# A change to a kernel

A Trainium2 kernel in raw Bass for eight cores. Each change is traced through the code before it is run; then its result is given, and at the end why.

## The inputs

From the reference program:

~~~python
kernel_name = 'mk_recurrent_d1_jaxref_2048_569d60'
~~~

The reference program's inputs, by name, type and shape, before any split over the cores:

~~~text
L0_attn_x: float32 [4, 2048, 2048]
L0_attn_mask: float32 [2, 1, 2048, 2048]
L0_attn_freqs_cos: float32 [16, 32]
L0_attn_freqs_sin: float32 [16, 32]
L0_attn_w_cq: float32 [2048, 1536]
L0_attn_q_norm_w: float32 [1536]
L0_attn_w_dq_nope: float32 [1536, 2048]
L0_attn_w_dq_rope: float32 [1536, 1024]
L0_attn_w_ckv: float32 [2048, 512]
L0_attn_kv_norm_w: float32 [512]
L0_attn_w_dk_nope: float32 [512, 2048]
L0_attn_w_dv: float32 [512, 2048]
L0_attn_w_k_rope: float32 [2048, 64]
L0_attn_w_proj: float32 [2048, 2048]
L0_ffn_W1: float32 [8192, 2048]
L0_ffn_W2: float32 [2048, 8192]
~~~

## The kernel

This version passes the check below. Parts that the changes do not touch are left out, as marked.

~~~python
import numpy as np
import concourse.bass as bass
import concourse.mybir as mybir
from concourse.bass_utils import run_bass_kernel_spmd
F32 = mybir.dt.float32
BF16 = mybir.dt.bfloat16
AF = mybir.ActivationFunctionType
ALU = mybir.AluOpType
AX = mybir.AxisListType
B, S, D = 4, 2048, 2048
H, D_NOPE, D_ROPE, D_V = 16, 128, 64, 128
R_Q, R_KV = 1536, 512
D_FF = 8192
EPS = 1e-5
D_QK = D_NOPE + D_ROPE
V_SCALE = float(np.float32(1.0) / np.sqrt(np.float32(H * D_V)))
QMAX, QMIN = 32767.0, -32768.0
MAGIC = 12582912.0
NEG = -1.0e30
OWN = [[0, 3, 4, 7, 8, 11, 12, 15],
       [1, 2, 5, 6, 9, 10, 13, 14]]
def build_program():
    nc = bass.Bass("TRN2", target_bir_lowering=False)
    x_d = nc.dram_tensor("xall", [S, D], F32, kind="ExternalInput")
    cst_d = nc.dram_tensor("consts", [128, 676], F32, kind="ExternalInput")
    w_ckv_d = nc.dram_tensor("wckv", [128, 4 * 2048], F32, kind="ExternalInput")
    w_kr_d = nc.dram_tensor("wkr", [128, 16 * 128], F32, kind="ExternalInput")
    w_cq_d = nc.dram_tensor("wcq", [12, 128, 2048], F32, kind="ExternalInput")
    w_dq_d = nc.dram_tensor("wdq", [24, 128, 1536], F32, kind="ExternalInput")
    w_dk_d = nc.dram_tensor("wdk", [H, 128, 512], F32, kind="ExternalInput")
    w_dv_d = nc.dram_tensor("wdv", [H, 128, 512], F32, kind="ExternalInput")
    w_pr_d = nc.dram_tensor("wpr", [4, 16, 128, 512], F32, kind="ExternalInput")
    w1_d = nc.dram_tensor("w1", [64, 128, 2048], F32, kind="ExternalInput")
    w2_d = nc.dram_tensor("w2", [64, 128, 2048], F32, kind="ExternalInput")
    out_d = nc.dram_tensor("out", [8 * 128, D], F32, kind="ExternalOutput")
    nkv_d = nc.dram_tensor("nkvD", [2, 4, 128, S], BF16)
    kr_d = nc.dram_tensor("krD", [2, 128, S], BF16)
    q_d = nc.dram_tensor("qD", [2, H, 128, 1024], BF16)
    qr_d = nc.dram_tensor("qrD", [H, 128, 1024], BF16)
    g_d = nc.dram_tensor("gD", [8, 4, 128, 512], F32)
    o_d = nc.dram_tensor("oD", [2, H, 128, 1024], BF16)
    heap = nc.alloc_sbuf_tensor("heap", [128, 53120], F32)
    heapb = heap[:, :].bitcast(BF16)
    banks = [nc.alloc_psum_tensor("pb%d" % i, [128, 512], F32) for i in range(8)]
    def f(c0, n, p0=0, p1=128):
        return heap[p0:p1, c0:c0 + n]
    def b(c0, n, p0=0, p1=128):
        return heapb[p0:p1, c0:c0 + n]
    C_IN = 0
    ident, ones = f(0, 128), f(128, 128)
    gq, gkv = (lambda m: f(640 + m, 1)), (lambda m: f(652 + m, 1))
    cos_t, sin_t = f(656, 8), f(664, 8)
    eps_c, epsq_c, magic_c = f(672, 1), f(673, 1), f(674, 1)
    identb = b(2 * 680, 128)
    maskb = b(2 * 744, 384)
    r2_t, r2_tmp = f(936, 8), f(1136, 8)
    r2 = lambda p: f(936 + p, 1)
    st_bn = lambda u, c: f(944 + 40 * (u % 2) + 6 * c, 6)
    st_bn4 = lambda u: f(944 + 40 * (u % 2), 24)
    st_mv = lambda u, k, n=1: f(944 + 40 * (u % 2) + 24 + k, n)
    st_u = lambda u: f(944 + 40 * (u % 2) + 26, 1)
    st_mr = lambda u: f(944 + 40 * (u % 2) + 27, 1)
    mx_t = lambda u, c, n=1: f(1040 + 16 * (u % 2) + c, n)
    nm_t = lambda u: f(1040 + 16 * (u % 2) + 4, 1)
    den_t = lambda u, c, n=1: f(1040 + 16 * (u % 2) + 5 + c, n)
    rc_t = lambda u: f(1040 + 16 * (u % 2) + 9, 1)
    XN, Z = 1152, 17536
    def xn(lo, kc, c0, n):
        return b(2 * XN + 16384 * lo + 1024 * kc + c0, n)
    def xt(g, lo, kc, n=256):
        return b(2 * Z + 8192 * (g % 2) + 4096 * lo + 256 * kc, n)
    x_t = lambda u, c0=0, n=2048: f(Z + 8192 + 2048 * (u % 2) + c0, n)
    xn_t = lambda u, c0=0, n=2048: f(Z + 12288 + 2048 * (u % 2) + c0, n)
    ckv_w = lambda lo, mc, kc, n=128: b(2 * (Z + 16384) + 8192 * lo + 2048 * mc + 128 * kc, n)
    kr_w = lambda lo, kc, n=128: b(2 * (Z + 24576) + 2048 * lo + 128 * kc, n)
    nkvf = lambda g, c0=0, n=1024: f(Z + 26624 + 1024 * (g % 2) + c0, n)
    sq_t = lambda c0, n: f(Z + 28672 + c0, n)
    ssum_t, rk_t = f(Z + 29696, 256), f(Z + 29952, 256)
    nk_st = lambda lo: b(2 * (Z + 30208) + 1024 * lo, 1024)
    kr_st = lambda lo: b(2 * (Z + 31232) + 256 * lo, 256)
    wf_a = lambda k, n: f(Z + 31488 + 1024 * (k % 2), n)
    nq = lambda lo, mc, c0, n: b(2 * Z + 12288 * lo + 1024 * mc + c0, n)
    cq_w = lambda lo, mc, kc, n=128: b(2 * (Z + (33536, 12288)[mc % 2]) + 2048 * lo + 128 * kc, n)
    sqt = lambda n2: f(Z + 14336 + 512 * (n2 % 2), 512)
    sqacc = lambda hf: f(Z + 15360 + 512 * hf, 512)
    rqb = lambda hf: f(Z + 29696 + 512 * hf, 512)
    dq_w = lambda lo, t, kc, n=128: b(2 * (Z + 16384 + 1536 * (t % 3)) + 1536 * lo + 128 * kc, n)
    qf_t = lambda n3, p0=0, p1=128: f(Z + 20992 + 512 * (n3 % 2), 512, p0, p1)
    qn_st = lambda k, lo, c0, n: b(2 * (Z + 22016 + 1024 * k) + 1024 * lo + c0, n)
    qr_st = lambda k, c0, n, p0=0, p1=128: b(2 * (Z + 24064) + 1024 * k + c0, n, p0, p1)
    w1_t = lambda c, kc, n=128: b(2 * (Z + 25088) + 2048 * (c % 4) + 128 * kc, n)
    w2_t = lambda q, kc, n=512: b(2 * (Z + 12288) + 2048 * (q % 4) + 512 * kc, n)
    acc_t = lambda tt, nt: f(Z + 2048 * tt + (0 if tt < 6 else 4096) + 512 * nt, 512)
    a_t = lambda c, lo, c0, n: b(2 * (Z + (20480, 29184)[(c // 4) % 2] + 1024 * (c % 4)) + 1024 * lo + c0, n)
    rb_t = lambda i: f(Z + 33280 + 512 * (i % 4), 512)
# ... lines 96 to 109 left out
    PW = [17408 + 512 * i for i in range(6)] + [33280 + 512 * i for i in range(4)] + \
        [25088 + 512 * i for i in range(8)] + [20480 + 512 * i for i in range(8)]
    pr_w = lambda n, lo, c0=0, w=512: b(2 * (Z + PW[n % 26]) + 512 * lo + c0, w)
    o_t = lambda h, lo, c0, n: b(2 * (XN + 1024 * h if h < 8 else Z + 1024 * h) + 1024 * lo + c0, n)
    gt = lambda o: f(XN + 8192 + 512 * (o % 4), 512)
    xr = lambda o: f(XN + 10240 + 512 * (o % 4), 512)
    y_t = lambda o: f(XN + 13312 + 512 * (o % 4), 512)
    def sem(name):
        return nc.alloc_semaphore(name="s_" + name)
    def sems(names):
        return [sem(n) for n in names.split()]
    cst_ld, cb_done, r2_done = sems("cst_ld cb_done r2_done")
    wf_ld = sems("wf_ld0 wf_ld1")
    wh_ld = sems("wh_ld0 wh_ld1 wh_ld2 wh_ld3")
    wsub = sem("wsub")
    x_ld = sems("x_ld0 x_ld1")
    bn_d, agg_d, sq_d, rec_d, mr_d, xn_d, tp, thi, tlo = sems("bn agg sqrt rec mr xn tp thi tlo")
    c_mm, c_cp, c_sq, ssa, ssb, ss_mm, rkq, rkr, nkn, nk_hi, nk_lo, kr_hi, kr_lo = \
        sems("c_mm c_cp c_sq ssa ssb ss_mm rkq rkr nkn nk_hi nk_lo kr_hi kr_lo")
    nk_out, kr_out = sems("nk_out kr_out")
    q_mm, q_hi, q_sq, q_lo, q_ac, rq_mm, rqq, rqr = sems("q_mm q_hi q_sq q_lo q_ac rq_mm rqq rqr")
    d_mm, qf_cp, d_hi, d_lo = sems("d_mm qf_cp d_hi d_lo")
    qn_out = sems("qn_out0 qn_out1")
    qr_out = sem("qr_out")
    w1_ld, w2_ld = sems("w1_ld0 w1_ld1 w1_ld2 w1_ld3"), sems("w2_ld0 w2_ld1 w2_ld2 w2_ld3")
    f1_mm, t_d, r1_d, r2_d, ge_d, a_hi, a_lo, f2_mm, acc_d, si_d, g_out = \
        sems("f1_mm t_d r1_d r2_d ge_d a_hi a_lo f2_mm acc_d si_d g_out")
    nkv_ld = sem("nkv_ld")
    q_ld = sems("q_ld0 q_ld1")
    kv_mm, kv_hi, kv_lo = sems("kv_mm kv_hi kv_lo")
    s_mm, mx_d, nm_d, e_d, den_d, rc_d, p_hi, p_lo = sems("s_mm mx_d nm_d e_d den_d rc_d p_hi p_lo")
    tr = [sems("trA0 trA1"), sems("trB0 trB1")]
    pv_mm, o_hi, o_lo = sems("pv_mm o_hi o_lo")
    o_out = sems("o_out0 o_out1")
    o_ld = [sem("o_ld%d" % h) for h in range(H)]
    pr_kc, p_mm, ym_d, yx_d = sems("pr_kc p_mm ym_d yx_d")
    gx_ld, y_out = sems("gx_ld0 gx_ld1 gx_ld2 gx_ld3"), sems("y_out0 y_out1 y_out2 y_out3")
    WJ = []
    for mc in range(4):
        for hf in range(2):
            c0 = 2048 * mc + 1024 * hf
            WJ.append((w_ckv_d[:, c0:c0 + 1024], wf_a(len(WJ), 1024),
                       ckv_w(0, mc, 8 * hf, 1024), ckv_w(1, mc, 8 * hf, 1024)))
    for hf in range(2):
        WJ.append((w_kr_d[:, 1024 * hf:1024 * (hf + 1)], wf_a(len(WJ), 1024),
                   kr_w(0, 8 * hf, 1024), kr_w(1, 8 * hf, 1024)))
    J_CQ = len(WJ)
    for mc in range(12):
        for hf in range(2):
            WJ.append((w_cq_d[mc][:, 1024 * hf:1024 * (hf + 1)], wf_a(len(WJ), 1024),
                       cq_w(0, mc, 8 * hf, 1024), cq_w(1, mc, 8 * hf, 1024)))
    J_DQ = len(WJ)
    for t in range(24):
        for hf in range(2):
            WJ.append((w_dq_d[t][:, 768 * hf:768 * (hf + 1)], wf_a(len(WJ), 768),
                       dq_w(0, t, 6 * hf, 768), dq_w(1, t, 6 * hf, 768)))
    J_KV = len(WJ)
    for h in range(H):
        WJ.append((w_dk_d[h], wf_b(len(WJ)), dk_w(h, 0, 0, 512), dk_w(h, 1, 0, 512)))
        WJ.append((w_dv_d[h], wf_b(len(WJ)), dv_w(h, 0, 0, 512), dv_w(h, 1, 0, 512)))
    J_PR = len(WJ)
    for n in range(64):
        WJ.append((w_pr_d[n // 16, n % 16], wf_b(len(WJ)), pr_w(n, 0), pr_w(n, 1)))
    def wload(e, k):
        if k >= 2:
            e.wait_ge(wsub, k - 1)
        e.dma_start(out=WJ[k][1], in_=WJ[k][0]).then_inc(wf_ld[k % 2], 16)
    def wcast(e, k):
        e.dma_start(out=WJ[k][2], in_=WJ[k][0]).then_inc(wh_ld[k % 4], 16)
    def wlow(e, k):
        e.wait_ge(wf_ld[k % 2], 16 * (k // 2 + 1))
        e.wait_ge(wh_ld[k % 4], 16 * (k // 4 + 1))
        e.tensor_tensor(WJ[k][3], WJ[k][1], WJ[k][2], ALU.subtract).then_inc(wsub, 1)
    CH, CHUNKS, CH_PREV = [], [], []
    bank_user = {}
    for h in range(H):
        for i in range(8):
            w = 128 * (i + 1)
            if i < 4:
                parts = [(4 + i % 2, w, 0, 0), (6 + i % 2, w, 1024, w)]
            else:
                parts = [(4, 512, 0, 0), (5, w - 512, 512, 512),
                         (6, 512, 1024, w), (7, w - 512, 1536, w + 512)]
            CH.append(len(CHUNKS))
            for part in parts:
                CH_PREV.append(bank_user.get(part[0], -1))
                bank_user[part[0]] = len(CHUNKS)
                CHUNKS.append(part)
    CH.append(len(CHUNKS))
    def kv_items(h, i):
        if i < 2:
            return [(False, h, 2 * i + j, 4 + 8 * h + 2 * i + j) for j in range(2)]
        if i >= 4 and h + 1 < H:
            return [(True, h + 1, i - 4, 4 + 8 * h + i)]
        return []
    K0 = [(True, 0, j, j) for j in range(4)]
    def pv_steps(h, i):
        if i in (2, 3) and h:
            return [(h - 1, 1, i - 2)]
        if i == 6:
            return [(h, 0, 0), (h, 0, 1)]
        return []
    def pv_end(h, g):
        return 2 * h + g + 1
    def piece_done(e, n):
        if n % 16 < 15:
            e.wait_ge(pr_kc, 15 * (n // 16) + n % 16 + 1)
        else:
            e.wait_ge(p_mm, 8 * (n // 16 + 1))
    def c_bank_free(e, n):
        g, m = n // 5, n % 5
        if m < 4:
            e.wait_ge(c_cp, 4 * g + m + 1)
        else:
            e.wait_ge(kr_lo, g + 1)
    def sync_prog(e):
        e.dma_start(out=f(C_IN, 676), in_=cst_d[:, :]).then_inc(cst_ld, 16)
        def x_load(u):
            if u >= 2:
                e.wait_ge(xn_d, u - 1)
            e.dma_start(out=x_t(u), in_=x_d[128 * u:128 * (u + 1), :]).then_inc(x_ld[u % 2], 16)
        x_load(0)
        wload(e, 0)
        wload(e, 1)
        x_load(1)
        for u in range(2, 16):
            if u < 7:
                wload(e, 2 * u - 2)
                wload(e, 2 * u - 1)
            x_load(u)
        for k in range(J_CQ + 2, J_KV):
            wload(e, k)
        e.wait_ge(f1_mm, 128)
        e.wait_ge(nk_out, 32 * 8)
        e.wait_ge(kr_out, 32 * 8)
        for lo in range(2):
            for kc in range(4):
                e.dma_start(out=nkv(lo, kc, 0, 2048), in_=nkv_d[lo, kc]).then_inc(nkv_ld, 16)
        for lo in range(2):
            e.dma_start(out=krr(lo, 0, 2048), in_=kr_d[lo]).then_inc(nkv_ld, 16)
        def q_load(h):
            if h >= 2:
                e.wait_ge(s_mm, CH[8 * (h - 1)])
            ld = q_ld[h % 2]
            for lo in range(2):
                e.dma_start(out=q_t(h, lo, 0, 1024), in_=q_d[lo, h]).then_inc(ld, 16)
            e.dma_start(out=qr_t(h, 0, 1024), in_=qr_d[h]).then_inc(ld, 16)
# ... lines 257 to 259 left out
        for k in range(J_KV, J_KV + 2):
            wload(e, k)
        q_load(0)
        q_load(1)
# ... lines 264 to 266 left out
        for k in range(J_KV + 2, J_KV + 4):
            wload(e, k)
        e.wait_ge(g_out, 16 * 32)
        for h in range(H):
            for i in range(8):
                u = 8 * h + i
                w = 128 * (i + 1)
                grp, q0 = i // 4, 128 * (i % 4)
                pt = ptb if grp else pta
                ld = tr[grp][i % 2]
                if h and i % 4 == 0:
# ... lines 278 to 292 left out
        for h in range(H):
# ... lines 294 to 297 left out
            if h == 15:
                for n in range(15, 18):
                    wload(e, J_PR + n)
            e.wait_ge(o_out[0], 32 * (h + 1))
            e.wait_ge(o_out[1], 32 * (h + 1))
            for lo in range(2):
                e.dma_start(out=o_t(h, lo, 0, 1024), in_=o_d[lo, h]).then_inc(o_ld[h], 16)
            if h < 15:
                wload(e, J_PR + h)
        e.wait_ge(s_mm, CH[-1])
        def gx_load(o):
            nt, tt = o // 8, o % 8
            if o >= 4:
                e.wait_ge(yx_d, o - 3)
            e.dma_start(out=gt(o), in_=g_d[tt, nt]).then_inc(gx_ld[o % 4], 16)
            e.dma_start(out=xr(o), in_=x_d[128 * tt:128 * (tt + 1), 512 * nt:512 * (nt + 1)]).then_inc(gx_ld[o % 4], 16)
        for n in range(18, 26):
            wload(e, J_PR + n)
        for o in range(4):
            gx_load(o)
        for nt in range(4):
            for n in range(26 + 16 * nt, min(64, 26 + 16 * (nt + 1))):
                wload(e, J_PR + n)
            for tt in range(8):
                o = 8 * nt + tt
                e.wait_ge(yx_d, o + 1)
                e.dma_start(out=out_d[128 * tt:128 * (tt + 1), 512 * nt:512 * (nt + 1)],
                            in_=y_t(o)).then_inc(y_out[o % 4], 16)
                if o + 4 < 32:
                    gx_load(o + 4)
        for j in range(4):
            e.wait_ge(y_out[j], 16 * 8)
    def gpsimd_prog(e):
        wcast(e, 0)
        wcast(e, 1)
        for k in range(2, J_CQ):
            wcast(e, k)
            wlow(e, k - 2)
        def a1_store(g):
            e.wait_ge(nk_hi, g + 1)
            e.dma_start(out=nkv_d[0][:, :, 256 * g:256 * (g + 1)].rearrange("m p t -> p m t"),
                        in_=nk_st(0).rearrange("p (m t) -> p m t", t=256)).then_inc(nk_out, 16)
            e.wait_ge(nk_lo, g + 1)
            e.dma_start(out=nkv_d[1][:, :, 256 * g:256 * (g + 1)].rearrange("m p t -> p m t"),
                        in_=nk_st(1).rearrange("p (m t) -> p m t", t=256)).then_inc(nk_out, 16)
            e.wait_ge(kr_lo, g + 1)
            for lo in range(2):
                e.dma_start(out=kr_d[lo][:, 256 * g:256 * (g + 1)], in_=kr_st(lo)).then_inc(kr_out, 16)
        wcast(e, J_CQ)
        wlow(e, J_CQ - 2)
        wcast(e, J_CQ + 1)
        wlow(e, J_CQ - 1)
        wlow(e, J_CQ)
        wlow(e, J_CQ + 1)
        for g in range(7):
            a1_store(g)
        e.wait_ge(tp, 60)
        wcast(e, J_CQ + 2)
        wcast(e, J_CQ + 3)
        wlow(e, J_CQ + 2)
        wlow(e, J_CQ + 3)
        a1_store(7)
        for mc in range(12):
            if mc + 2 < 12:
                e.wait_ge(q_mm, 2 * (mc + 1))
                for j in range(2):
                    wcast(e, J_CQ + 2 * (mc + 2) + j)
            elif mc == 10:
                for j in range(2):
                    wcast(e, J_DQ + j)
            for hf in range(2):
                n2 = 2 * mc + hf
                e.wait_ge(q_sq, n2 + 1)
                if mc == 0:
                    e.tensor_copy(sqacc(hf), sqt(n2)).then_inc(q_ac, 1)
                else:
                    e.wait_ge(q_ac, n2 - 1)
                    e.tensor_tensor(sqacc(hf), sqacc(hf), sqt(n2), ALU.add).then_inc(q_ac, 1)
            if mc + 2 < 12:
                for j in range(2):
                    wlow(e, J_CQ + 2 * (mc + 2) + j)
            elif mc == 10:
                wlow(e, J_DQ)
                wlow(e, J_DQ + 1)
        for t in range(1, 3):
            for j in range(2):
                wcast(e, J_DQ + 2 * t + j)
            for j in range(2):
                wlow(e, J_DQ + 2 * t + j)
        for t in range(24):
            p, k = t // 3, t % 3
            if t + 3 < 24:
                e.wait_ge(d_mm, 2 * (t + 1))
                for j in range(2):
                    wcast(e, J_DQ + 2 * (t + 3) + j)
                for j in range(2):
                    wlow(e, J_DQ + 2 * (t + 3) + j)
            else:
                if t == 21:
# ... lines 397 to 408 left out
        def low(c):
            for hf in range(2):
                i = 2 * c + hf
                e.wait_ge(a_hi, i + 1)
                e.tensor_tensor(a_t(c, 1, 512 * hf, 512), rb_t(i), a_t(c, 0, 512 * hf, 512),
                                ALU.subtract).then_inc(a_lo, 1)
        for c in range(64):
            low(c)
# ... lines 417 to 428 left out
        def o_store(h, g):
            i = 2 * h + g
            e.wait_ge(o_lo, i + 1)
            for lo in range(2):
                e.dma_start(out=o_d[lo, h][:, 512 * g:512 * (g + 1)], in_=o_st(i, lo)).then_inc(o_out[g], 16)
# ... lines 434 to 453 left out
        def piece(n):
            if n == 10:
                e.wait_ge(s_mm, CH[-1])
            if n == 18:
                e.wait_ge(pv_mm, 32)
            if n >= 26:
                piece_done(e, n - 26)
            wcast(e, J_PR + n)
        for n in range(18):
            piece(n)
            if n:
                wlow(e, J_PR + n - 1)
        o_store(15, 1)
        wlow(e, J_PR + 17)
        for n in range(18, 26):
            piece(n)
            wlow(e, J_PR + n)
        for nt in range(4):
            for n in range(26 + 16 * nt, min(64, 26 + 16 * (nt + 1))):
                piece(n)
                wlow(e, J_PR + n)
            for tt in range(8):
                o = 8 * nt + tt
                e.wait_ge(ym_d, o + 1)
                e.tensor_tensor(y_t(o), y_t(o), xr(o), ALU.add).then_inc(yx_d, 1)
    def w1_load(e, c):
        if c >= 4:
            e.wait_ge(f1_mm, 2 * (c - 3))
        elif c == 0:
            e.wait_ge(nk_lo, 8)
        e.dma_start(out=w1_t(c, 0, 2048), in_=w1_d[c]).then_inc(w1_ld[c % 4], 16)
    def w2_load(e, q):
        if q >= 4:
            e.wait_ge(f2_mm, 8 * (q - 3))
        e.dma_start(out=w2_t(q, 0, 2048), in_=w2_d[q]).then_inc(w2_ld[q % 4], 16)
    def tensor_prog(e):
        def mm3(o, wh, wl, xh, xl, first, last):
            e.matmul(o, wh, xh, start=first, stop=False)
            e.matmul(o, wh, xl, start=False, stop=False)
            return e.matmul(o, wl, xh, start=False, stop=last)
        def T(u):
            e.wait_ge(xn_d, u + 1)
            for c in range(4):
                qd = 4 * u + c
                if qd >= 3:
                    e.wait_ge(tlo, qd - 2)
                for q in range(4):
                    i = e.transpose(banks[qd % 3][:, 128 * q:128 * (q + 1)],
                                    xn_t(u, 512 * c + 128 * q, 128), ident)
                i.then_inc(tp, 1)
        def C(g, m):
            n = 5 * g + m
            if m == 0:
                e.wait_ge(tlo, 8 * (g + 1))
            if g == 0:
                e.wait_ge(wsub, 2 * (m + 1))
            if n >= 4:
                c_bank_free(e, n - 4)
            o = banks[4 + n % 4][:, 0:256]
            for kc in range(16):
                if g < 4:
                    xh, xl = xn(0, kc, 256 * g, 256), xn(1, kc, 256 * g, 256)
                else:
                    xh, xl = xt(g, 0, kc), xt(g, 1, kc)
                wh, wl = (ckv_w(0, m, kc), ckv_w(1, m, kc)) if m < 4 else (kr_w(0, kc), kr_w(1, kc))
                i = mm3(o, wh, wl, xh, xl, kc == 0, kc == 15)
            i.then_inc(c_mm, 1)
        def ss(g):
            e.wait_ge(ssb, g + 1)
            if g:
                e.wait_ge(rkq, g)
            e.matmul(banks[3][:, 0:256], ones, ssum_t, start=True, stop=True).then_inc(ss_mm, 1)
        e.wait_ge(cst_ld, 16)
        T(0)
        T(1)
        for g in range(8):
            C(g, 0)
            if g < 7:
                T(2 * g + 2)
            if g:
                ss(g - 1)
            C(g, 1)
            C(g, 2)
            if g < 7:
                T(2 * g + 3)
            C(g, 3)
            C(g, 4)
        for mc in range(12):
            e.wait_ge(wsub, J_CQ + 2 * (mc + 1))
            for hf in range(2):
                n2 = 2 * mc + hf
# ... lines 545 to 559 left out
        for t in range(24):
            if t == 1:
                e.wait_ge(q_ac, 24)
                for hf in range(2):
                    e.wait_ge(q_lo, 17 + hf)
                    e.matmul(banks[hf][:, 0:512], ones, sqacc(hf), start=True, stop=True).then_inc(rq_mm, 1)
            e.wait_ge(wsub, J_DQ + 2 * (t + 1))
            e.wait_ge(q_lo, 24)
            for hf in range(2):
# ... lines 569 to 577 left out
        def F1(c):
            e.wait_ge(w1_ld[c % 4], 16 * (c // 4 + 1))
            for hf in range(2):
                if c >= 2:
                    e.wait_ge(t_d, 2 * (c - 2) + hf + 1)
                else:
                    e.wait_ge(qf_cp, 48)
                o = banks[2 * (c % 2) + hf][:, 0:512]
                for kc in range(16):
                    e.matmul(o, w1_t(c, kc), xn(0, kc, 512 * hf, 512), start=(kc == 0), stop=False)
                    i = e.matmul(o, w1_t(c, kc), xn(1, kc, 512 * hf, 512), start=False, stop=(kc == 15))
                i.then_inc(f1_mm, 1)
# ... lines 590 to 608 left out
        def KV(item):
            is_k, h, j, n = item
            e.wait_ge(wsub, J_KV + 2 * h + (1 if is_k else 2))
            if n >= 3:
                e.wait_ge(kv_lo, n - 2)
# ... lines 614 to 671 left out
        e.wait_ge(acc_d, 512)
        e.wait_ge(cb_done, 2)
        for h in range(H):
            for i in range(8):
# ... lines 676 to 685 left out
        for nt in range(4):
            for kc in range(16):
                n = 16 * nt + kc
                e.wait_ge(wsub, J_PR + n + 1)
                if nt == 0:
                    e.wait_ge(o_ld[kc], 32)
                for tt in range(8):
                    if nt and kc == 0:
                        e.wait_ge(ym_d, 8 * (nt - 1) + tt + 1)
                    o = banks[tt][:, 0:512]
                    oh, ol = o_t(kc, 0, 128 * tt, 128), o_t(kc, 1, 128 * tt, 128)
                    e.matmul(o, oh, pr_w(n, 0), start=(kc == 0), stop=False)
                    e.matmul(o, ol, pr_w(n, 0), start=False, stop=False)
                    i = e.matmul(o, oh, pr_w(n, 1), start=False, stop=(kc == 15))
                    if kc == 15:
                        i.then_inc(p_mm, 1)
                if kc < 15:
                    i.then_inc(pr_kc, 1)
    def vector_prog(e):
        def stats(u):
            e.wait_ge(x_ld[u % 2], 16 * (u // 2 + 1))
            if u >= 2:
                e.wait_ge(xn_d, u - 1)
            for c in range(4):
                e.bn_stats(st_bn(u, c), x_t(u, 512 * c, 512)).then_inc(bn_d, 1)
            e.wait_ge(bn_d, 4 * (u + 1))
            e.bn_aggr(st_mv(u, 0, 2), st_bn4(u)).then_inc(agg_d, 1)
            e.wait_ge(sq_d, u + 1)
            e.reciprocal(st_u(u), st_u(u)).then_inc(rec_d, 1)
            e.wait_ge(rec_d, u + 1)
            e.tensor_scalar(st_mr(u), st_mv(u, 0), st_u(u), -1.0, ALU.mult, ALU.mult).then_inc(mr_d, 1)
        def t_dst(u, c, lo):
            if u < 8:
                v = b(2 * XN + 16384 * lo + 4096 * c, 4096).rearrange("p (k t) -> p k t", t=1024)
                return v[:, :, 128 * u:128 * (u + 1)]
            v = xt(u // 2, lo, 4 * c, 1024).rearrange("p (k t) -> p k t", t=256)
            return v[:, :, 128 * (u % 2):128 * (u % 2 + 1)]
        def t_low(u):
            for c in range(4):
                qd = 4 * u + c
                e.wait_ge(thi, qd + 1)
                e.tensor_tensor(t_dst(u, c, 1), banks[qd % 3][:, 0:512], t_dst(u, c, 0),
                                ALU.subtract).then_inc(tlo, 1)
        def sums(g):
            e.wait_ge(c_sq, g + 1)
            e.tensor_add(sq_t(0, 512), sq_t(0, 512), sq_t(512, 512)).then_inc(ssa, 1)
            e.wait_ge(ssa, g + 1)
            if g:
                e.wait_ge(ss_mm, g)
            e.tensor_add(ssum_t, sq_t(0, 256), sq_t(256, 256)).then_inc(ssb, 1)
        def norm(g):
            e.wait_ge(rkq, g + 1)
            e.reciprocal(rk_t, rk_t).then_inc(rkr, 1)
            e.wait_ge(rkr, g + 1)
            for mc in range(4):
                t = nkvf(g, 256 * mc, 256)
                e.scalar_tensor_tensor(t, t, gkv(mc), rk_t, ALU.mult, ALU.mult).then_inc(nkn, 1)
            e.wait_ge(nk_hi, g + 1)
            if g:
                e.wait_ge(nk_out, 32 * g)
            e.tensor_tensor(nk_st(1), nkvf(g), nk_st(0), ALU.subtract).then_inc(nk_lo, 1)
        def kr_low(g):
            e.wait_ge(kr_hi, g + 1)
            if g:
                e.wait_ge(kr_out, 32 * g)
            e.tensor_tensor(kr_st(1), banks[4 + (5 * g + 4) % 4][:, 0:256], kr_st(0),
                            ALU.subtract).then_inc(kr_lo, 1)
        e.wait_ge(cst_ld, 16)
        e.tensor_copy(identb, ident).then_inc(cb_done, 1)
        e.tensor_copy(maskb, f(256, 384)).then_inc(cb_done, 1)
        e.tensor_mul(r2_t, cos_t, cos_t).then_inc(r2_done, 1)
        e.tensor_mul(r2_tmp, sin_t, sin_t).then_inc(r2_done, 1)
        e.wait_ge(r2_done, 2)
        e.tensor_add(r2_t, r2_t, r2_tmp).then_inc(r2_done, 1)
        stats(0)
        stats(1)
        t_low(0)
        stats(2)
        t_low(1)
        for g in range(8):
            if g < 7:
                stats(2 * g + 3)
                t_low(2 * g + 2)
            if g:
                norm(g - 1)
            if g < 7:
                if 2 * g + 4 < 16:
                    stats(2 * g + 4)
                t_low(2 * g + 3)
            sums(g)
            kr_low(g)
        for n2 in range(24):
            mc, hf = n2 // 2, n2 % 2
            if n2 == 2:
                norm(7)
            e.wait_ge(q_sq, n2 + 1)
            e.scalar_tensor_tensor(nq(1, mc, 512 * hf, 512), banks[n2 % 8][:, 0:512], gq(mc),
                                   nq(0, mc, 512 * hf, 512), ALU.mult, ALU.subtract).then_inc(q_lo, 1)
        for hf in range(2):
            e.wait_ge(rqq, hf + 1)
            e.reciprocal(rqb(hf), rqb(hf)).then_inc(rqr, 1)
        e.wait_ge(r2_done, 3)
        for t in range(24):
            p, k = t // 3, t % 3
            for hf in range(2):
# ... lines 791 to 797 left out
                if k < 2:
                    e.tensor_mul(qf_t(n3), o, rqb(hf)).then_inc(qf_cp, 1)
                else:
                    e.scalar_tensor_tensor(qf_t(n3), o, r2(p), rqb(hf), ALU.mult, ALU.mult).then_inc(qf_cp, 1)
            for hf in range(2):
                n3 = 2 * t + hf
                e.wait_ge(d_hi, n3 + 1)
                if k < 2:
                    e.tensor_tensor(qn_st(k, 1, 512 * hf, 512), qf_t(n3), qn_st(k, 0, 512 * hf, 512),
                                    ALU.subtract).then_inc(d_lo, 1)
                else:
                    e.tensor_tensor(qr_st(0, 512 * hf, 512, 64, 128), qf_t(n3, 0, 64),
                                    qr_st(0, 512 * hf, 512, 0, 64), ALU.subtract)
                    e.tensor_tensor(qr_st(1, 512 * hf, 512, 0, 64), qf_t(n3, 64, 128),
                                    qr_st(1, 512 * hf, 512, 64, 128), ALU.subtract).then_inc(d_lo, 1)
        def rnd(c):
            for hf in range(2):
                i = 2 * c + hf
                e.wait_ge(t_d, i + 1)
                e.tensor_scalar(rb_t(i), rb_t(i), MAGIC, QMIN, ALU.subtract, ALU.max).then_inc(r1_d, 1)
                e.wait_ge(r1_d, i + 1)
                e.tensor_scalar_min(rb_t(i), rb_t(i), QMAX).then_inc(r2_d, 1)
        def high(c):
            s = c // 4
            if c == 0:
                for par in range(2):
                    e.wait_ge(qn_out[par], 32 * 8)
                e.wait_ge(qr_out, 32 * 8)
            if c % 4 == 0 and s >= 2:
                e.wait_ge(f2_mm, 32 * (s - 1))
            for hf in range(2):
                i = 2 * c + hf
                e.wait_ge(ge_d, i + 1)
                e.tensor_copy(a_t(c, 0, 512 * hf, 512), rb_t(i)).then_inc(a_hi, 1)
        def add(q):
            s, nt = q // 4, q % 4
            for tt in range(8):
                o8 = 8 * q + tt
                e.wait_ge(f2_mm, o8 + 1)
                if s == 0:
                    e.tensor_copy(acc_t(tt, nt), banks[4 + tt % 4][:, 0:512]).then_inc(acc_d, 1)
                else:
                    e.wait_ge(acc_d, o8 - 31)
                    e.tensor_add(acc_t(tt, nt), acc_t(tt, nt), banks[4 + tt % 4][:, 0:512]).then_inc(acc_d, 1)
# ... lines 842 to 849 left out
        def kv_low(item):
            is_k, h, j, n = item
            e.wait_ge(kv_hi, n + 1)
            o = banks[1 + n % 3][:, 0:512]
            if is_k:
                e.tensor_tensor(k_t(h, 1, 512 * j, 512), o, k_t(h, 0, 512 * j, 512), ALU.subtract).then_inc(kv_lo, 1)
            else:
                e.scalar_tensor_tensor(v_t(h, 1, 4 * j, 512), o, V_SCALE, v_t(h, 0, 4 * j, 512),
                                       ALU.mult, ALU.subtract).then_inc(kv_lo, 1)
        def row_max(u):
            n = CH[u + 1] - CH[u]
            if u >= 2:
                e.wait_ge(nm_d, u - 1)
            for ch in range(CH[u], CH[u + 1]):
                bank, w, k0, c0 = CHUNKS[ch]
                e.wait_ge(s_mm, ch + 1)
                e.reduce_max(mx_t(u, ch - CH[u]), banks[bank][:, 0:w], axis=AX.X).then_inc(mx_d, 1)
            e.wait_ge(mx_d, CH[u + 1])
            if u >= 2:
                e.wait_ge(e_d, CH[u - 1])
            e.tensor_reduce(nm_t(u), mx_t(u, 0, n), axis=AX.X, op=ALU.max, negate=True).then_inc(nm_d, 1)
        def denom(u):
            n = CH[u + 1] - CH[u]
            e.wait_ge(e_d, CH[u + 1])
            if u >= 2:
                e.wait_ge(p_lo, u - 1)
            e.reduce_sum(rc_t(u), den_t(u, 0, n), axis=AX.X).then_inc(den_d, 1)
            e.wait_ge(den_d, u + 1)
            e.reciprocal(rc_t(u), rc_t(u)).then_inc(rc_d, 1)
        def p_low(u):
            n = 256 * (u % 8 + 1)
            e.wait_ge(p_hi, u + 1)
            e.scalar_tensor_tensor(ph_t(u, 1, 0, n), p_t(u, 0, n), rc_t(u), ph_t(u, 0, 0, n),
                                   ALU.mult, ALU.subtract).then_inc(p_lo, 1)
        def o_low(h, g):
            i = 2 * h + g
            e.wait_ge(o_hi, i + 1)
            e.tensor_tensor(o_st(i, 1), banks[0][:, 0:512], o_st(i, 0), ALU.subtract).then_inc(o_lo, 1)
        for item in K0:
            kv_low(item)
# ... lines 890 to 907 left out
    def scalar_prog(e):
        def t_dst(u, c):
            if u < 8:
                v = b(2 * XN + 4096 * c, 4096).rearrange("p (k t) -> p k t", t=1024)
                return v[:, :, 128 * u:128 * (u + 1)]
            v = xt(u // 2, 0, 4 * c, 1024).rearrange("p (k t) -> p k t", t=256)
            return v[:, :, 128 * (u % 2):128 * (u % 2 + 1)]
        def norm_x(u):
            e.wait_ge(agg_d, u + 1)
            e.activation(st_u(u), st_mv(u, 1), AF.Sqrt, bias=eps_c, scale=1.0).then_inc(sq_d, 1)
            e.wait_ge(mr_d, u + 1)
            if u >= 2:
                e.wait_ge(tp, 4 * (u - 1))
            e.activation(xn_t(u), x_t(u), AF.Identity, bias=st_mr(u), scale=st_u(u)).then_inc(xn_d, 1)
        def t_high(u):
            g = u // 2
            if g >= 6:
                e.wait_ge(c_mm, 5 * (g - 1))
            for c in range(4):
                qd = 4 * u + c
                e.wait_ge(tp, qd + 1)
                e.activation(t_dst(u, c), banks[qd % 3][:, 0:512], AF.Copy).then_inc(thi, 1)
        def c_copy(g, m):
            n = 5 * g + m
            e.wait_ge(c_mm, n + 1)
            if m == 0 and g >= 2:
                e.wait_ge(nk_lo, g - 1)
            e.activation(nkvf(g, 256 * m, 256), banks[4 + n % 4][:, 0:256], AF.Copy).then_inc(c_cp, 1)
        def squares(g):
            e.wait_ge(c_cp, 4 * (g + 1))
            if g:
                e.wait_ge(ssb, g)
            e.activation(sq_t(0, 1024), nkvf(g), AF.Square).then_inc(c_sq, 1)
        def kr_high(g):
            n = 5 * g + 4
            e.wait_ge(c_mm, n + 1)
            if g:
                e.wait_ge(kr_out, 32 * g)
            e.activation(kr_st(0), banks[4 + n % 4][:, 0:256], AF.Copy).then_inc(kr_hi, 1)
        def norm_k(g):
            e.wait_ge(ss_mm, g + 1)
            if g:
                e.wait_ge(nkn, 4 * g)
            e.activation(rk_t, banks[3][:, 0:256], AF.Sqrt, bias=eps_c, scale=1.0 / R_KV).then_inc(rkq, 1)
            e.wait_ge(nkn, 4 * (g + 1))
            if g:
                e.wait_ge(nk_out, 32 * g)
                e.wait_ge(nk_lo, g)
            e.activation(nk_st(0), nkvf(g), AF.Copy).then_inc(nk_hi, 1)
        e.wait_ge(cst_ld, 16)
        norm_x(0)
        norm_x(1)
        t_high(0)
        norm_x(2)
        t_high(1)
        for g in range(8):
            if g < 7:
                norm_x(2 * g + 3)
                t_high(2 * g + 2)
            if g:
                norm_k(g - 1)
            c_copy(g, 0)
            c_copy(g, 1)
            if 2 * g + 4 < 16:
                norm_x(2 * g + 4)
            c_copy(g, 2)
            if g < 7:
                t_high(2 * g + 3)
            c_copy(g, 3)
            squares(g)
            kr_high(g)
        for n2 in range(24):
            mc, hf = n2 // 2, n2 % 2
# ... lines 981 to 983 left out
            e.wait_ge(q_mm, n2 + 1)
            e.activation(nq(0, mc, 512 * hf, 512), o, AF.Copy, scale=gq(mc)).then_inc(q_hi, 1)
            if n2 >= 2:
                e.wait_ge(q_ac, n2 - 1)
            e.activation(sqt(n2), o, AF.Square).then_inc(q_sq, 1)
        for hf in range(2):
            e.wait_ge(rq_mm, hf + 1)
            e.activation(rqb(hf), banks[hf][:, 0:512], AF.Sqrt, bias=epsq_c, scale=float(D_QK) / R_Q).then_inc(rqq, 1)
        for t in range(24):
            p, k = t // 3, t % 3
            for hf in range(2):
                n3 = 2 * t + hf
                e.wait_ge(qf_cp, n3 + 1)
                if k < 2:
                    if p:
                        e.wait_ge(qn_out[k], 32 * p)
                    e.activation(qn_st(k, 0, 512 * hf, 512), qf_t(n3), AF.Copy).then_inc(d_hi, 1)
                else:
                    if p:
                        e.wait_ge(qr_out, 32 * p)
                    e.activation(qr_st(0, 512 * hf, 512, 0, 64), qf_t(n3, 0, 64), AF.Copy)
                    e.activation(qr_st(1, 512 * hf, 512, 64, 128), qf_t(n3, 64, 128), AF.Copy).then_inc(d_hi, 1)
        def shift(c):
            for hf in range(2):
                i = 2 * c + hf
                e.wait_ge(f1_mm, i + 1)
                if i >= 4:
                    e.wait_ge(a_lo, i - 3)
                elif i == 0:
                    e.wait_ge(wsub, J_KV)
                e.activation(rb_t(i), banks[2 * (c % 2) + hf][:, 0:512], AF.Identity,
                             bias=magic_c, scale=10.0).then_inc(t_d, 1)
        def gelu(c):
            for hf in range(2):
                i = 2 * c + hf
                e.wait_ge(r2_d, i + 1)
                e.activation(rb_t(i), rb_t(i), AF.Gelu_apprx_tanh, scale=0.1).then_inc(ge_d, 1)
        for c in range(64):
            shift(c)
# ... lines 1023 to 1027 left out
        def kv_high(item):
            is_k, h, j, n = item
            e.wait_ge(kv_mm, n + 1)
            o = banks[1 + n % 3][:, 0:512]
            if is_k:
                e.activation(k_t(h, 0, 512 * j, 512), o, AF.Copy).then_inc(kv_hi, 1)
            else:
                e.activation(v_t(h, 0, 4 * j, 512), o, AF.Copy, scale=V_SCALE).then_inc(kv_hi, 1)
        def exps(u):
            e.wait_ge(nm_d, u + 1)
            if u >= 2:
                e.wait_ge(p_lo, u - 1)
            for ch in range(CH[u], CH[u + 1]):
                bank, w, k0, c0 = CHUNKS[ch]
                e.activation(p_t(u, c0, w), banks[bank][:, 0:w], AF.Exp, bias=nm_t(u), scale=1.0,
                             accum_out=den_t(u, ch - CH[u])).then_inc(e_d, 1)
        def o_high(h, g):
            i = 2 * h + g
            e.wait_ge(pv_mm, i + 1)
            if h:
                e.wait_ge(o_out[g], 32 * h)
            e.activation(o_st(i, 0), banks[0][:, 0:512], AF.Copy).then_inc(o_hi, 1)
        for item in K0:
            kv_high(item)
# ... lines 1052 to 1062 left out
        def _(e):
            sync_prog(e)
        @block.gpsimd
        def _(e):
            gpsimd_prog(e)
        @block.tensor
        def _(e):
            tensor_prog(e)
        @block.vector
        def _(e):
            vector_prog(e)
        @block.scalar
        def _(e):
            scalar_prog(e)
# ... lines 1077 to 1082 left out
    def arr(a):
        return np.asarray(a, f32)
    def cc(a):
        return np.ascontiguousarray(a)
    def chunks(w, n, m):
        k = w.shape[0] // 128
        return cc(w.reshape(k, 128, n, m).transpose(2, 1, 0, 3).reshape(n, 128, k * m))
# ... lines 1090 to 1154 left out
~~~

## The check

Each version is built for the chip and then run in the instruction-level simulator with its race detector on. The run must end, and the outputs must be finite and agree with the reference within bounds. A version can fail by a data race, a semaphore race, a deadlock, NaN or inf, wrong values, a read of memory that it has not written, or a refusal by the build. The simulator fills memory that was never written with NaN and refuses most reads of bytes that still belong to an earlier tile.

## Change 1, to the kernel above

~~~diff
--- before.py
+++ after.py
@@ -79,6 +79,7 @@
     nk_st = lambda lo: b(2 * (Z + 30208) + 1024 * lo, 1024)
     kr_st = lambda lo: b(2 * (Z + 31232) + 256 * lo, 256)
     wf_a = lambda k, n: f(Z + 31488 + 1024 * (k % 2), n)
+    wf_0 = lambda k: f(Z + 1024 * k if k < 8 else Z + 31488 + 1024 * (k % 2), 1024)
     nq = lambda lo, mc, c0, n: b(2 * Z + 12288 * lo + 1024 * mc + c0, n)
     cq_w = lambda lo, mc, kc, n=128: b(2 * (Z + (33536, 12288)[mc % 2]) + 2048 * lo + 128 * kc, n)
     sqt = lambda n2: f(Z + 14336 + 512 * (n2 % 2), 512)
@@ -121,7 +122,9 @@
     cst_ld, cb_done, r2_done = sems("cst_ld cb_done r2_done")
     wf_ld = sems("wf_ld0 wf_ld1")
     wh_ld = sems("wh_ld0 wh_ld1 wh_ld2 wh_ld3")
-    wsub = sem("wsub")
+    wsub, w0_hi, msk_ld = sems("wsub w0_hi msk_ld")
+    w0_ld = [sem("w0_ld%d" % k) for k in range(10)]
+    x0_ld = sems("x0_ld0 x0_ld1 x0_ld2 x0_ld3")
     x_ld = sems("x_ld0 x_ld1")
     bn_d, agg_d, sq_d, rec_d, mr_d, xn_d, tp, thi, tlo = sems("bn agg sqrt rec mr xn tp thi tlo")
     c_mm, c_cp, c_sq, ssa, ssb, ss_mm, rkq, rkr, nkn, nk_hi, nk_lo, kr_hi, kr_lo = \
@@ -148,10 +151,10 @@
     for mc in range(4):
         for hf in range(2):
             c0 = 2048 * mc + 1024 * hf
-            WJ.append((w_ckv_d[:, c0:c0 + 1024], wf_a(len(WJ), 1024),
+            WJ.append((w_ckv_d[:, c0:c0 + 1024], wf_0(len(WJ)),
                        ckv_w(0, mc, 8 * hf, 1024), ckv_w(1, mc, 8 * hf, 1024)))
     for hf in range(2):
-        WJ.append((w_kr_d[:, 1024 * hf:1024 * (hf + 1)], wf_a(len(WJ), 1024),
+        WJ.append((w_kr_d[:, 1024 * hf:1024 * (hf + 1)], wf_0(len(WJ)),
                    kr_w(0, 8 * hf, 1024), kr_w(1, 8 * hf, 1024)))
     J_CQ = len(WJ)
     for mc in range(12):
@@ -171,14 +174,24 @@
     for n in range(64):
         WJ.append((w_pr_d[n // 16, n % 16], wf_b(len(WJ)), pr_w(n, 0), pr_w(n, 1)))
     def wload(e, k):
-        if k >= 2:
+        if k >= J_CQ:
             e.wait_ge(wsub, k - 1)
-        e.dma_start(out=WJ[k][1], in_=WJ[k][0]).then_inc(wf_ld[k % 2], 16)
+        if k < J_CQ:
+            e.dma_start(out=WJ[k][1], in_=WJ[k][0]).then_inc(w0_ld[k], 16)
+        else:
+            e.dma_start(out=WJ[k][1], in_=WJ[k][0]).then_inc(wf_ld[k % 2], 16)
     def wcast(e, k):
         e.dma_start(out=WJ[k][2], in_=WJ[k][0]).then_inc(wh_ld[k % 4], 16)
+    def whigh(e, k):
+        e.wait_ge(w0_ld[k], 16)
+        e.activation(WJ[k][2], WJ[k][1], AF.Copy).then_inc(w0_hi, 1)
     def wlow(e, k):
-        e.wait_ge(wf_ld[k % 2], 16 * (k // 2 + 1))
-        e.wait_ge(wh_ld[k % 4], 16 * (k // 4 + 1))
+        if k < J_CQ:
+            e.wait_ge(w0_hi, k + 1)
+            e.tensor_tensor(WJ[k][3], WJ[k][1], WJ[k][2], ALU.subtract).then_inc(wsub, 1)
+            return
+        e.wait_ge(wf_ld[k % 2], 16 * ((k - J_CQ) // 2 + 1))
+        e.wait_ge(wh_ld[k % 4], 16 * ((k - (J_CQ + (k - J_CQ) % 4)) // 4 + 1))
         e.tensor_tensor(WJ[k][3], WJ[k][1], WJ[k][2], ALU.subtract).then_inc(wsub, 1)
     CH, CHUNKS, CH_PREV = [], [], []
     bank_user = {}
@@ -223,19 +236,28 @@
         else:
             e.wait_ge(kr_lo, g + 1)
     def sync_prog(e):
-        e.dma_start(out=f(C_IN, 676), in_=cst_d[:, :]).then_inc(cst_ld, 16)
+        for c in range(4):
+            e.dma_start(out=x_t(0, 512 * c, 512), in_=x_d[0:128, 512 * c:512 * (c + 1)]).then_inc(x0_ld[c], 16)
+        e.dma_start(out=f(C_IN, 256), in_=cst_d[:, 0:256]).then_inc(cst_ld, 16)
+        e.dma_start(out=f(C_IN + 640, 36), in_=cst_d[:, 640:676]).then_inc(cst_ld, 16)
         def x_load(u):
             if u >= 2:
-                e.wait_ge(xn_d, u - 1)
+                e.wait_ge(xn_d, 4 * (u - 1))
             e.dma_start(out=x_t(u), in_=x_d[128 * u:128 * (u + 1), :]).then_inc(x_ld[u % 2], 16)
-        x_load(0)
-        wload(e, 0)
-        wload(e, 1)
         x_load(1)
-        for u in range(2, 16):
-            if u < 7:
-                wload(e, 2 * u - 2)
-                wload(e, 2 * u - 1)
+        for k in range(4):
+            wload(e, k)
+        x_load(2)
+        for k in range(4, 8):
+            wload(e, k)
+        x_load(3)
+        for k in range(8, 10):
+            wload(e, k)
+        e.dma_start(out=f(C_IN + 256, 384), in_=cst_d[:, 256:640]).then_inc(msk_ld, 16)
+        for u in range(4, 16):
+            if u == 8:
+                wload(e, J_CQ)
+                wload(e, J_CQ + 1)
             x_load(u)
         for k in range(J_CQ + 2, J_KV):
             wload(e, k)
@@ -328,11 +350,8 @@
         for j in range(4):
             e.wait_ge(y_out[j], 16 * 8)
     def gpsimd_prog(e):
-        wcast(e, 0)
-        wcast(e, 1)
-        for k in range(2, J_CQ):
-            wcast(e, k)
-            wlow(e, k - 2)
+        for k in range(J_CQ):
+            wlow(e, k)
         def a1_store(g):
             e.wait_ge(nk_hi, g + 1)
             e.dma_start(out=nkv_d[0][:, :, 256 * g:256 * (g + 1)].rearrange("m p t -> p m t"),
@@ -343,14 +362,14 @@
             e.wait_ge(kr_lo, g + 1)
             for lo in range(2):
                 e.dma_start(out=kr_d[lo][:, 256 * g:256 * (g + 1)], in_=kr_st(lo)).then_inc(kr_out, 16)
-        wcast(e, J_CQ)
-        wlow(e, J_CQ - 2)
-        wcast(e, J_CQ + 1)
-        wlow(e, J_CQ - 1)
-        wlow(e, J_CQ)
-        wlow(e, J_CQ + 1)
         for g in range(7):
             a1_store(g)
+            if g == 0:
+                wcast(e, J_CQ)
+                wcast(e, J_CQ + 1)
+            if g == 1:
+                wlow(e, J_CQ)
+                wlow(e, J_CQ + 1)
         e.wait_ge(tp, 60)
         wcast(e, J_CQ + 2)
         wcast(e, J_CQ + 3)
@@ -492,9 +511,9 @@
             e.matmul(o, wh, xl, start=False, stop=False)
             return e.matmul(o, wl, xh, start=False, stop=last)
         def T(u):
-            e.wait_ge(xn_d, u + 1)
             for c in range(4):
                 qd = 4 * u + c
+                e.wait_ge(xn_d, qd + 1)
                 if qd >= 3:
                     e.wait_ge(tlo, qd - 2)
                 for q in range(4):
@@ -523,10 +542,17 @@
             if g:
                 e.wait_ge(rkq, g)
             e.matmul(banks[3][:, 0:256], ones, ssum_t, start=True, stop=True).then_inc(ss_mm, 1)
-        e.wait_ge(cst_ld, 16)
+        e.wait_ge(cst_ld, 32)
         T(0)
         T(1)
-        for g in range(8):
+        C(0, 0)
+        C(0, 1)
+        T(2)
+        C(0, 2)
+        C(0, 3)
+        T(3)
+        C(0, 4)
+        for g in range(1, 8):
             C(g, 0)
             if g < 7:
                 T(2 * g + 2)
@@ -703,10 +729,13 @@
                     i.then_inc(pr_kc, 1)
     def vector_prog(e):
         def stats(u):
-            e.wait_ge(x_ld[u % 2], 16 * (u // 2 + 1))
+            if u:
+                e.wait_ge(x_ld[u % 2], 16 * ((u + 1) // 2))
             if u >= 2:
-                e.wait_ge(xn_d, u - 1)
+                e.wait_ge(xn_d, 4 * (u - 1))
             for c in range(4):
+                if u == 0:
+                    e.wait_ge(x0_ld[c], 16)
                 e.bn_stats(st_bn(u, c), x_t(u, 512 * c, 512)).then_inc(bn_d, 1)
             e.wait_ge(bn_d, 4 * (u + 1))
             e.bn_aggr(st_mv(u, 0, 2), st_bn4(u)).then_inc(agg_d, 1)
@@ -750,19 +779,18 @@
                 e.wait_ge(kr_out, 32 * g)
             e.tensor_tensor(kr_st(1), banks[4 + (5 * g + 4) % 4][:, 0:256], kr_st(0),
                             ALU.subtract).then_inc(kr_lo, 1)
-        e.wait_ge(cst_ld, 16)
-        e.tensor_copy(identb, ident).then_inc(cb_done, 1)
-        e.tensor_copy(maskb, f(256, 384)).then_inc(cb_done, 1)
-        e.tensor_mul(r2_t, cos_t, cos_t).then_inc(r2_done, 1)
-        e.tensor_mul(r2_tmp, sin_t, sin_t).then_inc(r2_done, 1)
-        e.wait_ge(r2_done, 2)
-        e.tensor_add(r2_t, r2_t, r2_tmp).then_inc(r2_done, 1)
         stats(0)
         stats(1)
         t_low(0)
+        t_low(1)
         stats(2)
-        t_low(1)
-        for g in range(8):
+        t_low(2)
+        stats(3)
+        t_low(3)
+        stats(4)
+        sums(0)
+        kr_low(0)
+        for g in range(1, 8):
             if g < 7:
                 stats(2 * g + 3)
                 t_low(2 * g + 2)
@@ -774,6 +802,14 @@
                 t_low(2 * g + 3)
             sums(g)
             kr_low(g)
+        e.wait_ge(cst_ld, 32)
+        e.wait_ge(msk_ld, 16)
+        e.tensor_copy(identb, ident).then_inc(cb_done, 1)
+        e.tensor_copy(maskb, f(256, 384)).then_inc(cb_done, 1)
+        e.tensor_mul(r2_t, cos_t, cos_t).then_inc(r2_done, 1)
+        e.tensor_mul(r2_tmp, sin_t, sin_t).then_inc(r2_done, 1)
+        e.wait_ge(r2_done, 2)
+        e.tensor_add(r2_t, r2_t, r2_tmp).then_inc(r2_done, 1)
         for n2 in range(24):
             mc, hf = n2 // 2, n2 % 2
             if n2 == 2:
@@ -918,9 +954,13 @@
             e.wait_ge(mr_d, u + 1)
             if u >= 2:
                 e.wait_ge(tp, 4 * (u - 1))
-            e.activation(xn_t(u), x_t(u), AF.Identity, bias=st_mr(u), scale=st_u(u)).then_inc(xn_d, 1)
+            for c in range(4):
+                e.activation(xn_t(u, 512 * c, 512), x_t(u, 512 * c, 512), AF.Identity,
+                             bias=st_mr(u), scale=st_u(u)).then_inc(xn_d, 1)
         def t_high(u):
             g = u // 2
+            if g == 4:
+                e.wait_ge(wsub, J_CQ)
             if g >= 6:
                 e.wait_ge(c_mm, 5 * (g - 1))
             for c in range(4):
@@ -954,13 +994,33 @@
                 e.wait_ge(nk_out, 32 * g)
                 e.wait_ge(nk_lo, g)
             e.activation(nk_st(0), nkvf(g), AF.Copy).then_inc(nk_hi, 1)
-        e.wait_ge(cst_ld, 16)
+        e.wait_ge(cst_ld, 32)
         norm_x(0)
         norm_x(1)
         t_high(0)
+        whigh(e, 0)
+        whigh(e, 1)
+        t_high(1)
+        whigh(e, 2)
+        whigh(e, 3)
         norm_x(2)
-        t_high(1)
-        for g in range(8):
+        c_copy(0, 0)
+        whigh(e, 4)
+        whigh(e, 5)
+        t_high(2)
+        c_copy(0, 1)
+        whigh(e, 6)
+        whigh(e, 7)
+        norm_x(3)
+        c_copy(0, 2)
+        whigh(e, 8)
+        whigh(e, 9)
+        t_high(3)
+        c_copy(0, 3)
+        squares(0)
+        norm_x(4)
+        kr_high(0)
+        for g in range(1, 8):
             if g < 7:
                 norm_x(2 * g + 3)
                 t_high(2 * g + 2)
~~~

### Trace

1. Hunks in order.
 - `wf_0`: fp32 staging at `Z + 1024*k` for k<8, the `wf_a` slots for k=8,9.
 - Semaphores `w0_hi`, `msk_ld`, ten `w0_ld`, four `x0_ld`.
 - `WJ` 0..9 take `wf_0`.
 - `wload`, `whigh`, `wlow`: jobs below `J_CQ`=10 are loaded without a wait, cast on ScalarE and subtracted on GpSimd; later counts are rebased.
 - `sync_prog`: x tile 0 in four pieces, constants in three, new load order.
 - `gpsimd_prog`: ten `wlow`, then casts 10 and 11 after `a1_store(0)` and their lows after `a1_store(1)`.
 - `T` waits `xn_d` per 512 columns, and the first group is unrolled on PE, DVE and ACT.
 - `stats`: new counts. The `identb`/`maskb`/`r2` setup moves later.
 - `norm_x`: four activations; `t_high` gains a `wsub` wait.

2. Staging bytes. `wf_0` 0..7 spans words Z..Z+8192. `xt` spans the same words, but `t_dst` uses it only for u>=8. `x_t` begins at Z+8192. Can `t_high(8)` overwrite staging still being read? `if g == 4: e.wait_ge(wsub, J_CQ)` needs all ten subtracts, each of which waited on its `w0_hi`, hence on its load and on the ACT read. `t_low(8)` writes the low half only after `thi`, later on that chain, and u=10 writes the other parity later on the same queue. Ordered.

3. Jobs 8 and 9 sit at Z+31488 and Z+32512. `wload(10)` reuses the first; `wait_ge(wsub, k - 1)` asks for 9, so low(8) is done. `wload(11)` asks for 10, so low(9) is done. `kr_st` ends at Z+31488 and cast 10 begins at Z+33536, so neither touches them. The top remains 17536+35584=53120, the heap size.

4. Rebased counts. `wf_ld[0]` first fires for k=10: (10-10)//2+1=1, wait 16. k=12 gives 32, its second load. `wh_ld`: k=10 uses index 2 and waits 16; k=11 uses index 3 and waits 16; k=12 uses index 0, whose first cast is now 12, and (12-12)//4+1=1; k=14 gives 32 on index 2, after 10 and 14. Can two DMAs in flight share a slot count? Casts 10 and 14 are separated by low(10), and each later `wload` waits on a `wsub` covering the previous load of its parity. The Trainium skill warns that a partial count is ambiguous with two DMAs in flight on one semaphore; here only the full sum is awaited.

5. `cst_ld` has two DMAs, but every printed wait is 32, their total. They cover columns 0..255 and 640..675: `ident`, `ones`, gains, cos/sin and the eps and magic columns. The mask columns 256..639 come under `msk_ld`, and `maskb` copies after `wait_ge(msk_ld, 16)`. DVE no longer waits for constants first, but its first constant, `gkv` in `norm(0)`, follows `rkq` from ACT, which waited for 32.

6. Moved setup: who reads it? PE waits `cb_done` 2 before attention, and DVE waits `r2_done` 3 before its r2 scaling. Words 680..935, 936..943 and 1136..1143 lie below `XN`=1152 and outside the printed statistics tiles, which end at 1072. Nothing before the new place names them.

7. x counts. `x_ld[0]` now begins at u=2: (2+1)//2=1, wait 16. u=4 gives 32. `x_ld[1]`: u=1 gives 16, u=3 gives 32, u=15 gives 128, its eighth load. For u=0 each `bn_stats` waits its own `x0_ld[c]`. `x_load(u)` waits `xn_d` 4*(u-1), which is every piece of `norm_x(u-2)`: u=2 needs 4, u=15 needs 56. `stats` uses the same number, protecting `st_*`.

8. Transposes. T(u), piece c waits `xn_d` 4u+c+1, and `norm_x` writes exactly those 512 columns at that increment. The rewrite of `xn_t(u)` waits `tp` 4*(u-1), all of T(u-2). Sound for 0, 7 and 15.

9. Deadlock in the unrolled group? ACT: norm 0 and 1, high 0, whigh 0 and 1, high 1, whigh 2 and 3, norm 2, copy 0. Loads 0..3 have no wait. PE: T0, T1, C(0,0) with `tlo` 8 and `wsub` 2, both supplied. C(0,1) needs `wsub` 4, supplied before norm 2. `stats(2)` follows `t_low(1)` and needs `x_load(2)`, which needs `xn_d` 4. T(2), qd=11 needs `tlo` 9; DVE runs `t_low(2)` after `stats(2)`, and ACT runs `t_high(2)` after whigh 5.

10. Continuing: C(0,2) needs 6 (whigh 4 and 5 are before `t_high(2)`). C(0,3) needs 8 (whigh 6 and 7 are before `norm_x(3)`), so T(3) behind it runs. whigh 8 and 9 need loads queued after `x_load(3)`, which needs `xn_d` 8. C(0,4) needs 10 and `c_cp` 1. ACT does squares 0 and norm 4 before `kr_high(0)`; DVE does `stats(4)` before `sums(0)`. `stats(4)` needs `x_load(4)`, `xn_d` 12, done at norm 2. No cycle.

11. The loops from g=1 start at norm 5, high 4, stats 5, T(4), exactly where the unrolled parts stop. `norm_k(0)` needs `ss(0)`, which follows T(4) on PE. T(4), qd=19 needs `tlo` 17, supplied by `t_low(4)` after `stats(5)`; DVE has finished `kr_low(0)` by then.

12. Does GpSimd stall at low(10)? `wload(10)` is issued after `x_load(7)`, which needs `xn_d` 24, or norm 5, run at g=1. ACT first needs a store beyond `a1_store(1)` at `norm_k(3)` (`nk_out` 96), run in g=4. So the load comes without help from GpSimd. Late end: cast 12 still waits `tp` 60 before writing the even `xn_t` slot, last read by T(14).

13. PSUM. T banks rotate over three under `tlo` qd-2, so PE never writes a bank whose ACT or DVE read is pending. C banks 4..7 are guarded by `c_bank_free`: n=4 waits `c_cp` 1, n=8 waits `kr_lo` 1. ACT and DVE share bank 4 for kr only in sequence through `kr_hi`.

14. Legality. `whigh` is an fp32-to-bf16 SBUF activation. `wlow` on GpSimd reads and writes SBUF only. The printed semaphores number about 121 plus 16 new, below the 256 on the core, of which some are reserved. Left-out lines of `gpsimd_prog` and `sync_prog` are not judged.

15. Weighing: no suspicion survives. The riskiest new access is staging weights in the `xt` words, closed by `e.wait_ge(wsub, J_CQ)` in `t_high`. Next is the rebased counting, which closes for k=10..14. The forecast is that the version should pass.

Verdict before the run: it passes the check (chance of passing: 90 in 100).

### Result

The version passed the check. It also gave the right result on a Trainium2 chip.

## Why change 1 passed

A near version deadlocked:

~~~text
DeadlockException: Deadlock detected!
simulate(): machine quiescent with 5 timeline(s) still parked — deadlock:
  Core 0: ACT waits for PE, PE waits for DVE, DVE waits for ACT.
  Core 0: ACT is stuck at I-33377 (EventSemaphore, just before kernel.py:963): s_tp (Sem134) is 11 and must be >= 12. PE I-3792 (Matmult, kernel.py:520) would add 1, but comes 4 instructions after I-3788, where PE is stuck; 52 more instructions would add to it.
[cut]
~~~

From that version to this one:

~~~diff
--- before.py
+++ after.py
@@ -785,5 +785,11 @@
         t_low(1)
         stats(2)
-        for g in range(8):
+        t_low(2)
+        stats(3)
+        t_low(3)
+        stats(4)
+        sums(0)
+        kr_low(0)
+        for g in range(1, 8):
             if g < 7:
                 stats(2 * g + 3)
~~~

The riskiest point is the unrolled first group on DVE against the ScalarE order. `stats(u)` does not only read x: it contains `e.wait_ge(sq_d, u + 1)`, so it parks until `norm_x(u)` runs on ScalarE. ScalarE issues `norm_x(2)`, `t_high(2)`, `norm_x(3)`, `t_high(3)`, `norm_x(4)`. The passing DVE code mirrors this: `stats(2)`, `t_low(2)`, `stats(3)`, `t_low(3)`, `stats(4)`.

The near version goes from `stats(2)` into the loop at g=0, whose first lines are `stats(3)` and then `t_low(2)`. There `stats(3)` needs `sq_d` 4, from `norm_x(3)`. On ScalarE that stands behind `t_high(2)`, whose fourth piece waits for `tp` 12. The fourth piece of `T(2)`, qd=11, needs `tlo` 9, the first increment of `t_low(2)`.

That is the ring in the message: ACT waits for PE, PE for DVE, DVE for ACT, with `s_tp` at 11 against 12. PE's and DVE's waits are cut from the message, so `tlo` 9 and `sq_d` 4 come from the code and are likely. The deciding rule comes from the code's waits and each engine's program order. The line that prevents the ring is `t_low(2)` placed before `stats(3)`.

The trace in hindsight. The forecast was right. Step 9 decided it, with "DVE runs `t_low(2)` after `stats(2)`"; it leaves out that `t_low(2)` must also come before `stats(3)`, which the `sq_d` wait in `stats(3)` makes necessary.

Step 12 is false in "ACT first needs a store beyond `a1_store(1)` at `norm_k(3)` (`nk_out` 96), run in g=4": `kr_high(3)` in g=3 waits for `kr_out` 96, so it comes first. The conclusion survives, because `wload(10)` needs only `wsub` 9, which GpSimd gave earlier at low(8), and, through the `x_load(7)` ahead of it, `xn_d` 24 from `norm_x(5)` in g=1.

Step 13 is false in "ACT and DVE share bank 4 for kr only": the bank is `4 + (5 * g + 4) % 4`, so 4, 5, 6, 7 for g=0 to 3; `kr_hi` orders each.

The result settles the deadlock doubts for the printed order. Left-out lines of `gpsimd_prog` and `sync_prog` were not judged.

To carry over. When a loop's first trip is unrolled and reordered on one engine, list the waits hidden inside each helper (here `sq_d` in `stats`) and check that the partner engines' orders alternate the same way.
